# A change to a kernel

A Trainium2 kernel in raw Bass. Each change is traced through the code before it is run; then its result is given, and at the end why.

## The inputs

From the reference program:

~~~python
kernel_name = 'mk_conv_attn_hybrid_d2_conv_nchw96_2a633c'
~~~

The reference program's inputs, by name, type and shape:

~~~text
x: float32 [32, 96, 56, 56]
L0_conv_w1: float32 [576, 96, 1, 1]
L0_conv_g1: float32 [576]
L0_conv_b1: float32 [576]
L0_conv_w2: float32 [576, 1, 3, 3]
L0_conv_g2: float32 [576]
L0_conv_b2: float32 [576]
L0_conv_w3: float32 [96, 576, 1, 1]
L0_conv_g3: float32 [96]
L0_conv_b3: float32 [96]
L1_attn_w1: float32 [192, 96]
L1_attn_bn1_gamma: float32 [192]
L1_attn_bn1_beta: float32 [192]
L1_attn_bn1_mean: float32 [192]
L1_attn_bn1_var: float32 [192]
L1_attn_r: float32 [192, 192]
L1_attn_i: float32 [192, 192]
L1_attn_rb: float32 [192]
L1_attn_ib: float32 [192]
L1_attn_w2: float32 [96, 192]
L1_attn_bn2_gamma: float32 [96]
L1_attn_bn2_beta: float32 [96]
L1_attn_bn2_mean: float32 [96]
L1_attn_bn2_var: float32 [96]
L1_ffn_W1: float32 [384, 96]
L1_ffn_b1: float32 [384]
L1_ffn_W2: float32 [96, 384]
L1_ffn_b2: float32 [96]
~~~

## The kernel

This version passes the check below. Parts that the changes do not touch are left out, as marked.

~~~python
from contextlib import ExitStack
import numpy as np
import concourse.bass as bass
from concourse import mybir
ALU = mybir.AluOpType
ACT = mybir.ActivationFunctionType
AX = mybir.AxisListType
F32 = mybir.dt.float32
F16 = mybir.dt.float16
F8 = mybir.dt.float8e5
C = 96
PL = 576
GRP = 5
W = 56
TOK = W * W
PW = W + 2
ROWS = 8
CH = ROWS * W
# ... lines 19 to 22 left out
KH = W // 2 + 1
KP = 32
NJ = W // 2
TP = 2 * W
EPS = 1e-5
UN = PL // 64
SL = W // 2 + 1
QS = 7
QN = QS * W
NQ = TOK // QN
CS = 9
CN = CS * W
NP4 = NJ // 4
def wait_count(eng, sem, value):
    if isinstance(value, int) and value <= 0:
        return
    eng.wait_ge(sem, value)
def tables():
    n1, p2 = np.divmod(np.arange(TP), 2)
    k1 = np.arange(KH)
    t1 = np.zeros((TP, NJ, 2, 2, KP))
    t4 = np.zeros((2, 2, KP, NJ, W, 2))
    half = np.where((k1 == 0) | (k1 == KH - 1), 0.5, 1.0)[:, None]
    for j in range(NJ):
        for b in range(2):
# ... lines 48 to 52 left out
            n = 56 * np.arange(W) + 2 * j + b
# ... lines 54 to 56 left out
    k2 = np.arange(W)
    n2 = 2 * np.arange(NJ)[None, :] + np.arange(2)[:, None]
    th = 2 * np.pi * ((n2[:, :, None] * k2) % W) / W
    co, si = np.cos(th) / W, np.sin(th) / W
    g2 = np.zeros((2, 2, NJ, 2, W))
    g2[:, 0, :, 0], g2[:, 0, :, 1] = co, -si
    g2[:, 1, :, 0], g2[:, 1, :, 1] = si, co
    g3 = np.zeros((2, W, 2, 2, NJ))
# ... lines 65 to 72 left out
    return {
        "t1": t1.transpose(0, 1, 4, 2, 3).reshape(TP, NJ * 128).astype(f), "t4": t4.transpose(2, 0, 1, 3, 4, 5).reshape(128, NJ * TP).astype(f),
        "g2": g2.reshape(TP, TP).astype(f), "g3": g3.reshape(TP, TP).astype(f),
# ... lines 76 to 78 left out
def build(nc, x4, cw1, g1, b1, cw2, g2, b2, cw3, g3, b3, aw1, bn1g, bn1b, bn1m, bn1v, ar, ai, arb, aib,
# ... lines 80 to 91 left out
    with keep:
        def sb(name, shape, dt=F32, ctx=keep):
            return ctx.enter_context(nc.sbuf_tensor(name, shape, dt))
# ... lines 95 to 102 left out
        diag = sb("diag", [128, 2, 6])
# ... lines 104 to 122 left out
        def bn_finish(dve, link, mean, var, gamma, beta, al, out_s, out_b, tmp, s_var, s_std, base):
            link(nc.vector.tensor_scalar(tmp[0], var, al, al, ALU.mult, ALU.mult))
            nc.vector.tensor_scalar(tmp[0], tmp[0], EPS, None, ALU.add).then_inc(s_var, 1)
            dve.wait_ge(s_std, base + 1)
            link(nc.vector.reciprocal(tmp[1], tmp[0]))
            link(nc.vector.tensor_tensor(tmp[1], tmp[1], gamma, ALU.mult))
            link(nc.vector.tensor_scalar(out_s, tmp[1], al, None, ALU.mult))
            link(nc.vector.tensor_tensor(tmp[1], mean, out_s, ALU.mult))
            link(nc.vector.tensor_tensor(out_b, beta, tmp[1], ALU.subtract))
        st = ExitStack()
        with st:
# ... lines 134 to 194 left out
            for k, v in enumerate((ar, ai)):
                loads.append((diag[:, 0, k:k + 1], bass.AP(v.tensor, v.offset, [[H + 1, 128], [1, 1]])))
                for q in range(2):
                    loads.append((diag[64 * q:64 * q + 64, 1, k:k + 1],
                                  bass.AP(v.tensor, v.offset + 128 * (H + 1), [[H + 1, 64], [1, 1]])))
            for k, v in enumerate((arb, aib)):
                loads.append((diag[:, 0, 2 + k:3 + k], col(v)[0:128, :]))
                for q in range(2):
                    loads.append((diag[64 * q:64 * q + 64, 1, 2 + k:3 + k], col(v)[128:H, :]))
# ... lines 204 to 246 left out
            def _(dve):
# ... lines 248 to 259 left out
                for k, n in enumerate((C * PL, 9 * PL, C * PL)):
                    f = n // C
                    dve.wait_ge(s_abs, k + 1)
                    nc.vector.tensor_reduce(rows[:, 0:1], flat_abs[:, 0:f], AX.X, ALU.add).then_inc(s_rows, 1)
                    dve.wait_ge(s_tot, 2 * k + 1)
                    link(nc.vector.tensor_scalar(thr[:, k, 0:1], ps[0][:, 0:1], 1.0 / n, 0.7, ALU.mult, ALU.mult))
                    link(nc.vector.tensor_scalar(thr[:, k, 1:2], thr[:, k, 0:1], -1.0, None, ALU.mult))
                    link(nc.vector.tensor_scalar(flat_m[:, 0:f], flat_abs[:, 0:f], thr[0:C, k, 0:1], None, ALU.is_gt))
                    link(nc.vector.tensor_reduce(rows[:, 1:2], flat_m[:, 0:f], AX.X, ALU.add))
                    link(nc.vector.tensor_tensor(flat_m[:, 0:f], flat_m[:, 0:f], flat_abs[:, 0:f], ALU.mult))
                    nc.vector.tensor_reduce(rows[:, 2:3], flat_m[:, 0:f], AX.X, ALU.add).then_inc(s_rows, 1)
# ... lines 271 to 273 left out
                    link(nc.vector.tensor_tensor(alpha[:, k:k + 1], ps[1][:, 1:2], low[:, 1:2], ALU.mult))
                def ternary(dst, src, p, n, k):
                    link(nc.vector.tensor_scalar(low[0:p, 0:n], src, thr[0:p, k, 1:2], None, ALU.is_lt))
                    link(nc.vector.scalar_tensor_tensor(out=dst, in0=src, scalar=thr[0:p, k, 0:1], in1=low[0:p, 0:n],
                                                        op0=ALU.is_gt, op1=ALU.subtract))
# ... lines 279 to 284 left out
                nc.vector.tensor_scalar(abn[:, :, 3:4], abn[:, :, 3:4], EPS, None, ALU.add).then_inc(s_var, 1)
                dve.wait_ge(s_std, 1)
                for h in range(2):
                    g, b, m, v = (abn[:, h, k:k + 1] for k in range(4))
                    link(nc.vector.reciprocal(asc[:, 0, :], v))
                    link(nc.vector.tensor_tensor(asc[:, 1, :], asc[:, 0, :], g, ALU.mult))
                    link(nc.vector.tensor_scalar(aw1n[:, h, 0:C], aw1n[:, h, 0:C], asc[:, 1, :], None, ALU.mult))
                    link(nc.vector.tensor_reduce(asc[:, 2, :], aw1n[:, h, 0:C], AX.X, ALU.add))
                    link(nc.vector.tensor_scalar(asc[:, 2, :], asc[:, 2, :], 1.0 / C, None, ALU.mult))
                    link(nc.vector.tensor_scalar(aw1n[:, h, 0:C], aw1n[:, h, 0:C], asc[:, 2, :], None, ALU.subtract))
                    link(nc.vector.tensor_tensor(asc[:, 2, :], m, asc[:, 1, :], ALU.mult))
                    link(nc.vector.tensor_tensor(aw1n[:, h, C:C + 1], b, asc[:, 2, :], ALU.subtract))
                nc.vector.tensor_scalar(abn2[:, 3:4], abn2[:, 3:4], EPS, None, ALU.add).then_inc(s_var, 1)
# ... lines 298 to 300 left out
                link(nc.vector.tensor_tensor(asc[:, 1, :], asc[:, 0, :], g, ALU.mult))
                link(nc.vector.tensor_scalar(aw2n[:, :], aw2n[:, :], asc[:, 1, :], None, ALU.mult))
                link(nc.vector.tensor_tensor(asc[:, 2, :], m, asc[:, 1, :], ALU.mult))
                link(nc.vector.tensor_tensor(w2shift[:, :], b, asc[:, 2, :], ALU.subtract))
# ... lines 305 to 318 left out
                for k in range(2):
                    link(nc.vector.tensor_scalar(diag[:, :, 4 + k:5 + k], diag[:, :, 1 - k:2 - k], -1.0, None, ALU.mult))
        st = ExitStack()
        with st:
            xa = sb("xa", [C, 2, TOK], ctx=st)
            xT = sb("xT", [TP, 2, 4, C + 1], ctx=st)
# ... lines 325 to 329 left out
            tps = [st.enter_context(nc.psum_tensor(f"tps{k}", [TP, 4, 128], F32)) for k in range(2)]
# ... lines 331 to 355 left out
            def gram_tensor(pe, i):
                for m in range(2):
                    for g in range(NG + 1):
                        n = i * (2 * NG) + NG * m
                        if g < NG:
# ... lines 361 to 363 left out
                            for k in range(4):
                                at = (4 * g + k) * TP
                                ins = nc.tensor.transpose(tps[g % 2][:, k, 0:C], xa[:, m, at:at + TP], ident[0:C, 0:C])
# ... lines 367 to 391 left out
            def gram_scalar(act, i):
                for m in range(2):
                    for g in range(NG):
# ... lines 395 to 397 left out
                        nc.scalar.activation(xT[:, g % 2, :, 0:C], tps[g % 2][:, :, 0:C], ACT.Copy).then_inc(copied, 1)
# ... lines 399 to 406 left out
            def gram_vector(dve, i):
                for m in range(2):
                    dve.wait_ge(xt_used, i * (2 * NG) + NG * (m + 1))
                    dve.wait_ge(added, i * 2 + m)
                    nc.vector.tensor_tensor(gacc[:, :], gacc[:, :], gps[m][:, 0:C + 1], ALU.add).then_inc(added, 1)
            @block.vector
            def _(dve):
# ... lines 414 to 423 left out
                nc.vector.tensor_tensor(gacc[:, :], gacc[:, :], gps[0][:, 0:C + 1], ALU.add).then_inc(added, 1)
                dve.wait_ge(xt_used, 2 * NG)
                dve.wait_ge(added, 1)
                nc.vector.tensor_tensor(gacc[:, :], gacc[:, :], gps[1][:, 0:C + 1], ALU.add).then_inc(added, 1)
                for i in range(1, NP):
                    gram_vector(dve, i)
                for k, (a, n) in enumerate(((0, 512), (512, 64))):
                    dve.wait_ge(s_y, k + 1)
                    link(nc.vector.tensor_tensor(prod[:, a:a + n], t1e[:, a:a + n], yps[k][0:C, 0:n], ALU.mult))
# ... lines 433 to 437 left out
                link(nc.vector.tensor_scalar(mean, yps[0][:, 0:UN], 1.0 / COUNT, None, ALU.mult))
                link(nc.vector.tensor_scalar(var, yps[0][:, UN:2 * UN], 1.0 / COUNT, None, ALU.mult))
                link(nc.vector.tensor_tensor(gtmp[0][:, :], mean, mean, ALU.mult))
                link(nc.vector.tensor_tensor(var, var, gtmp[0][:, :], ALU.subtract))
# ... lines 442 to 444 left out
                for e in range(2):
                    link(nc.vector.tensor_scalar(s1m[:, e, :, :], s1[:, :, :], lane[:, 33 - e:34 - e], None, ALU.mult))
        st = ExitStack()
        with st:
            xin = sb("xin", [C, 2, TOK], ctx=st)
            xhi = sb("xhi", [C, 2, W, W], F16, ctx=st)
            xlo = sb("xlo", [C, 2, W, W], F16, ctx=st)
# ... lines 452 to 519 left out
            def conv1_tensor(pe, i, v):
# ... lines 521 to 525 left out
                for k in range(4):
                    for part in (xhi, xlo):
                        for q in range(4):
# ... lines 529 to 532 left out
                            else:
                                rows = slice(1 - y, W - y, W - 2)
                            cols = CN if k < 3 else 2 * W
# ... lines 536 to 539 left out
            def depthwise(pe, i, v):
# ... lines 541 to 544 left out
                for r in range(2):
# ... lines 546 to 548 left out
                    for part in (hhi, hlo):
                        for da in range(2):
                            for dx in range(3):
                                for g in range(2):
                                    half = slice(64 * g, 64 * g + 64)
                                    for j in range(2):
                                        a0 = QS * (2 * r + j) + da
                                        ins = nc.tensor.matmul(
                                            dw[64 * j:64 * j + 64, r, g, 0:QN],
                                            taps[half, u, da, dx, :, :].rearrange("p y c -> p (y c)"),
                                            part[half, s, a0:a0 + QS, dx:dx + W], start=(k == 0), stop=(k == 11))
# ... lines 560 to 587 left out
            def xhi_scalar(act, j, m, c):
# ... lines 589 to 591 left out
                nc.scalar.activation(to, xin[:, m, c * CH:c * CH + CH], ACT.Copy).then_inc(xhi_ready, 1)
            def xlo_pool(pool, j, m, c):
# ... lines 594 to 596 left out
                nc.gpsimd.tensor_tensor(to, xin[:, m, c * CH:c * CH + CH], hi, ALU.subtract).then_inc(xlo_ready, 1)
            def copy_first(act, i, v):
# ... lines 599 to 602 left out
                nc.scalar.activation(z2[:, v % 3, :, 0, :], dw[:, 0, :, 0:QN], ACT.Copy).then_inc(za_done, 1)
            def conv_scalar(act, i, before, more):
                for v in range(NV):
# ... lines 606 to 609 left out
                    src = c1[:, 0:3, 0:CN].rearrange("p k (a b) -> p k a b", b=W)
                    to = h32[:, s, 1:1 + 3 * CS, 1:1 + W].rearrange("p (k a) b -> p k a b", k=3)
                    nc.scalar.activation(to, src, ACT.Relu, bias=s1[:, 1, u:u + 1], scale=s1[:, 0, u:u + 1]
                                         ).then_inc(h_ready, 1)
                    act.wait_ge(c1_full, n * 4 + 4)
                    for e in range(2):
                        nc.scalar.activation(h32[:, s, (SL - 1) * e, 1:1 + W], c1[:, 3, W * e:W * e + W], ACT.Relu,
                                             bias=s1m[:, e, 1, u:u + 1], scale=s1m[:, e, 0, u:u + 1]
# ... lines 618 to 638 left out
            def conv_pool(pool, i, more):
                for v in range(NV):
# ... lines 641 to 647 left out
                    nc.gpsimd.tensor_tensor(to, h, hi, ALU.subtract).then_inc(lo_ready, 1)
# ... lines 649 to 679 left out
            def _(dve):
# ... lines 681 to 689 left out
                link(nc.vector.tensor_scalar(wv[:, 0, 0, :, :], w[:, :, 0, :], even, None, ALU.mult))
                link(nc.vector.tensor_scalar(wv[:, 0, 1, :, :], w[:, :, 0, :], odd, None, ALU.mult))
                link(nc.vector.tensor_scalar(wv[:, 1, 0, :, :], w[:, :, 2, :], even, None, ALU.mult))
                link(nc.vector.tensor_scalar(wv[:, 1, 1, :, :], w[:, :, 2, :], odd, None, ALU.mult))
                link(nc.vector.scalar_tensor_tensor(out=wv[:, 0, 0, :, :], in0=w[:, :, 1, :], scalar=odd,
                                                    in1=wv[:, 0, 0, :, :], op0=ALU.mult, op1=ALU.add))
                link(nc.vector.scalar_tensor_tensor(out=wv[:, 1, 1, :, :], in0=w[:, :, 1, :], scalar=even,
                                                    in1=wv[:, 1, 1, :, :], op0=ALU.mult, op1=ALU.add))
                one = lane[:, 0:32].unsqueeze(1).broadcast_to([128, UN * 3, 32])
                for da in range(2):
                    for y in range(2):
                        to = taps[:, :, da, :, y, :]
                        v = wv[:, da, y, :, :].unsqueeze(3).broadcast_to([128, UN, 3, 32])
                        nc.vector.tensor_tensor(to, one.rearrange("p (u x) c -> p u x c", u=UN), v,
                                                ALU.mult).then_inc(s_taps, 1)
# ... lines 705 to 717 left out
                link(nc.vector.tensor_tensor(sq, m, m, ALU.mult))
                nc.vector.tensor_tensor(e, e, sq, ALU.add).then_inc(s_mix, 1)
                dve.wait_ge(s_mixed, 1)
                link(nc.vector.tensor_scalar(mvt[:, :, :].rearrange("p t k -> p (t k)"), c1[:, 0, 0:2 * GRP], 0.25,
                                             None, ALU.mult))
                link(nc.vector.tensor_tensor(gtmp[0][:, :], mvt[:, :, 0], mvt[:, :, 0], ALU.mult))
                link(nc.vector.tensor_tensor(gtmp[0][:, :], mvt[:, :, 1], gtmp[0][:, :], ALU.subtract))
# ... lines 725 to 728 left out
        with st:
# ... lines 730 to 777 left out
            def project_scalar(act, i):
                for q in range(4):
                    for m in range(2):
                        act.wait_ge(ldm[q][m], i * 16 + 16)
                        for t in (2, 3, 0, 1):
                            v = z2m[:, q, 4 * m + t, :]
                            nc.scalar.activation(v, v, ACT.Relu, bias=s2[:, 1, t:t + 1], scale=s2[:, 0, t:t + 1]
                                                 ).then_inc(h2_ready, 1)
                    v = z2m[:, q, 8, :]
                    nc.scalar.activation(v, v, ACT.Relu, bias=s2[:, 1, 4:5], scale=s2[:, 0, 4:5]).then_inc(h2_ready, 1)
# ... lines 788 to 798 left out
            def _(pool):
                for n in range(4 * NP):
                    for m in range(2):
# ... lines 802 to 804 left out
                        nc.gpsimd.tensor_tensor(lo, h32, hi, ALU.subtract).then_inc(lo_ready, 1)
# ... lines 806 to 841 left out
            def project_vector(dve, i):
                for c in range(NQ):
# ... lines 844 to 846 left out
                    for m in range(2):
                        n = (i * NQ + c) * 2 + m + 1
                        bank = pps[(2 * c + m) % 8]
                        dve.wait_ge(p_full, n)
                        if c % 4 == 0 and m == 0:
                            wait_count(dve, stz[h], i * 32)
                        to = z3[:, h, m, c % 2, :].rearrange("p (a b) -> p a b", b=W)[:, o:o + 2 * QS - 1:2, :]
                        nc.vector.tensor_copy(to, bank[:, 0:QN].rearrange("p (a b) -> p a b", b=W)
                                              ).then_inc(z3_ready, 1)
                        nc.vector.bn_stats(stats[:, i, m, c * 6:c * 6 + 6], bank[:, 0:QN]).then_inc(s_stat, 1)
            @block.vector
            def _(dve):
                chain = [0]
                def link(ins):
                    chain[0] += 1
                    ins.then_inc(s_ch, 1)
                    dve.wait_ge(s_ch, chain[0])
                nc.vector.tensor_copy(w3h[:, :, :], w3T[:, 2:4, :]).then_inc(w3_ready, 1)
                for m in range(2):
                    split_vector(dve, 0, m)
                for i in range(NP):
                    project_vector(dve, i)
                dve.wait_ge(s_stat, NB * NQ)
                link(nc.vector.bn_aggr(mv[:, :], stats[:, :, :, :]))
                bn_finish(dve, link, mv[:, 0:1], mv[:, 1:2], bnp3[:, 0:1], bnp3[:, 1:2], alpha[0:C, 2:3],
                          s3[0:C, 0, :], s3[0:C, 1, :], (gtmp[0][:, :], gtmp[1][:, :]), s_var, s_std, 0)
        early.close()
        st = ExitStack()
        with st:
            tokens_stage(nc, st, NB, x, out, z3_d, t_d, a_d, c_d, t1_d, t4_d, g2_d, g3_d, mean_w, s3, w1a, w2p, w2q,
                         w2shift, diag, fq1, fq2, fqb1, fqb2, epsc)
NT = 2000
LAGS = 5
PLACES = {'load_in': (0, 143, 286, 429, 571, 714, 863),
 'act_bn3': (305, 464, 576, 733, 861, 1027, 1160),
 'pool_y': (325, 483, 595, 752, 880, 1046, 1179),
 'store_t': (1247,),
 'act_square1': (1674, 1957),
 'mean1': (1904, 2033),
 'square1': (1924, 2048),
 'act_mean1': (1946, 2066),
 'dve_var1': (1990, 2193),
 'act_std1': (2022, 2220),
 'row1': (2046, 2236),
 'w1': (2206, 2254, 2305, 2384, 2531, 2661, 2745, 2816, 2941, 2994, 3114, 3211, 3281, 3344),
 'dve_rstd1': (2233, 2279, 2326, 2404, 2626, 2686, 2772, 2894, 2962, 3019, 3149, 3236, 3302, 3366),
 'act_h': (2239, 2285, 2331, 2444, 2632, 2700, 2783, 2900, 2967, 3044, 3188, 3249, 3319, 3403),
 'stage1': (2270, 2400, 2547, 2599, 2761, 2832, 2888, 3010, 3142, 3227, 3297, 3360, 3435, 3531),
 'act_a': (2296, 2456, 2583, 2621, 2795, 2853, 2911, 3057, 3201, 3261, 3332, 3416, 3513, 3553),
 'store_a': (2469, 2634, 2883, 3070, 3274, 3429, 3566),
 'load_b': (3677, 3692, 3901, 4187),
# ... lines 898 to 903 stand in the diff
 'dve_wz': (4532, 4761, 4913, 5114, 5448, 5614, 5711, 5826),
 'stage3': (4584, 4780, 4979, 5167, 5498, 5628, 5736, 5840),
 'dve_c': (4675, 4802, 5055, 5241, 5546, 5653, 5795, 5862),
 'store_c': (4816, 5257, 5667, 5878),
 'load_d': (4916, 5472, 5766, 6038),
 'load_t': (5342, 5408, 5578, 5602, 5826, 5867, 6091),
 'stage4': (6191, 6239, 6291, 6369, 6421, 6516, 6568),
 'dve_residual': (6221, 6268, 6313, 6392, 6470, 6547, 6633),
 'act_square2': (6409, 6651),
 'mean2': (6439, 6680),
 'square2': (6458, 6695),
 'act_mean2': (6485, 6716),
 'dve_var2': (6511, 6779),
 'act_std2': (6537, 6810),
 'dve_rstd2': (6561, 6829),
 'spread_mean': (6798, 7195, 7481, 7755),
 'spread_rstd': (6961, 7248, 7552, 7798),
 'dve_centre': (6815, 6901, 7211, 7225, 7514, 7528, 7777),
 'dve_norm': (7025, 7041, 7276, 7290, 7567, 7581, 7813),
 'mlp1': (7060, 7066, 7112, 7134, 7140, 7163, 7318, 7324, 7381, 7387, 7433, 7456, 7611, 7617, 7646, 7653, 7708, 7714,
          7830, 7836, 7859),
 'act_h16': (7070, 7082, 7122, 7144, 7155, 7181, 7346, 7370, 7396, 7429, 7443, 7467, 7622, 7632, 7657, 7668, 7719,
             7730, 7840, 7851, 7869),
 'dve_bias1': (7086, 7096, 7156, 7165, 7173, 7203, 7362, 7384, 7417, 7462, 7471, 7481, 7636, 7646, 7671, 7683, 7733,
               7744, 7854, 7867, 7883),
 'dve_relu1': (7181, 7254, 7428, 7492, 7691, 7755, 7895),
 'mlp2': (7267, 7330, 7462, 7517, 7720, 7780, 7947),
 'act_o': (7289, 7358, 7485, 7539, 7743, 7802, 7993),
 'dve_bias2': (7308, 7374, 7542, 7561, 7791, 7832, 8020),
 'pool_out': (7317, 7382, 7551, 7577, 7800, 7841, 8029),
 'store_out': (8104,)}
def tokens_stage(nc, st, NB, x, out, z3_d, t_d, a_d, c_d, t1_d, t4_d, g2_d, g3_d, mean_w, s3, w1a, w2p, w2q, w2shift,
                 diag, fq1, fq2, fqb1, fqb2, epsc):
    def sb(name, shape, dt=F32):
        return st.enter_context(nc.sbuf_tensor(name, shape, dt))
    def sem(name):
        return st.enter_context(nc.semaphore(name))
    t1c = sb("t1c", [TP, NJ, 128])
    t4c = sb("t4c", [128, NJ, TP])
    g2c = sb("g2c", [TP, TP])
    g3c = sb("g3c", [TP, TP])
    row1 = sb("row1", [128, C])
    zin = sb("zin", [C, 3, CH])
    xin = sb("x_tok", [C, 3, CH])
    y = sb("y", [C + 1, 2, NJ, W, 2])
    sq = sb("sq", [C, 4, CH])
    m2a = sb("m2a", [128, CH])
    va = sb("va", [128, CH])
    rt = sb("rt", [TP, 2, 2, 1])
    h = sb("h", [TP, 2, 2 * H])
    a = sb("a", [128, 2, 4, H])
# ... lines 955 to 960 stand in the diff
    cc = sb("cc", [TP, 2, 8, C])
    d = sb("d", [128, NJ, C])
    tb = sb("tb", [C, TOK])
    m2b = sb("m2b", [128, CH])
    mrow = sb("mrow", [128, 2, CH])
    rrow = sb("rrow", [128, 2, CH])
    xc = sb("xc", [C, 2, CH])
    yq = sb("yq", [C, NCH, CH], F8)
    h16 = sb("h16", [128, 2, MT, CH], F16)
    hq = sb("hq", [128, 2, MT, CH], F8)
    o16 = sb("o16", [C, 4, CH], F16)
    onat = sb("onat", [C, W, W])
    WB, SB, X, CB, OB, L0, L1 = [
        st.enter_context(nc.psum_tensor(f"bank_{k}", [128, n, 512], F32))
        for k, n in (("w1", 1), ("s1", 1), ("x", 2), ("c", 1), ("o", 1), ("l0", 1), ("l1", 1))]
    LL = (L0, L1)
    xs = X[:, :, :].rearrange("p a (s c) -> p (a s) c", c=128)
    s_const, s_init, s_settled = sem("tables_loaded"), sem("constants_set"), sem("settled")
    ld_in = [sem(f"loaded_in{k}") for k in range(3)]
    bn3_done, y_done, st_t = sem("bn3_done"), sem("y_done"), sem("t_stored")
    sq1_done, sum1_full, m1_done, var1_done, max1_done, std1_done, ld_row = (
        sem(k) for k in ("ln1_squared", "ln1_sums", "ln1_mean2", "ln1_var", "ln1_var_max", "ln1_std", "ln1_row"))
    w1_full, rt_done, h_done, s1_full, a_done = (
        sem(k) for k in ("w1_done", "rstd_tokens", "h_done", "stage1_done", "a_copied"))
    st_a = [sem(f"a_stored{k}") for k in range(NP4)]
    ld_b = [sem(f"loaded_b{k}") for k in range(4)]
    x_full, ace_done, s0_done, sd_done, s1p_done, d1_done, r_done, z_done = (
        sem(k) for k in ("spectrum", "spectrum_scaled", "sum_real", "diff_real", "sum_imag", "diff_imag", "relu_plus",
                         "z_done"))
    w2_full, wz_done, s3_full, c_done = (sem(k) for k in ("w2_done", "wz_copied", "stage3_done", "c_copied"))
    st_c = [sem(f"c_stored{k}") for k in range(2)]
    ld_d, ld_t, ld_t6 = sem("loaded_d"), sem("loaded_t"), sem("loaded_t_last")
    s4_full, t2_done = sem("stage4_done"), sem("t2_done")
    sq2_done, sum2_full, mr_done, m2_done, var2_done, max2_done, std2_done, rs_done = (
        sem(k) for k in ("ln2_squared", "ln2_sums", "ln2_mean", "ln2_mean2", "ln2_var", "ln2_var_max", "ln2_std",
                         "ln2_rstd"))
    bm_full, xc_done, br_full, yq_done = (sem(k) for k in ("mean_spread", "centred", "rstd_spread", "normed"))
    f1_full, h16_done, hb_done, hq_done, f2_full, o_done, ob_done, out_done, st_out = (
        sem(k) for k in ("mlp1_done", "mlp1_copied", "mlp1_biased", "mlp1_quantised", "mlp2_done", "mlp2_copied",
                         "mlp2_biased", "out_done", "out_stored"))
    block = st.enter_context(nc.Block())
    NG = NJ // 2
    XG = ((0, 0, 8), (1, 0, 8), (0, 8, 8), (0, 16, 8), (1, 8, 7), (0, 24, 5))
    K_OF = ((0, 8), (8, 8), (16, 8), (24, 5))
    at = PLACES
    def here(s, name, live):
        return [(at[name].index(s + NT * lag), lag) for lag in range(len(live))
                if live[lag] and s + NT * lag in at[name]]
    def exists(image):
        return not isinstance(image, int) or image < NB
    def chunks_of(r):
# ... lines 1012 to 1017 left out
        for tau in range(NB + LAGS - 1):
# ... lines 1019 to 1035 left out
    def load_b(sp, f, k):
# ... lines 1037 to 1041 left out
        k0, n = K_OF[k]
        src = a_d[f, 4 * k0:4 * (k0 + n)].rearrange("(k q) j c -> (q j) k c", q=4)
        sp.dma_start(bt[:, k0:k0 + n, :], src).then_inc(ld_b[k], 16)
# ... lines 1045 to 1111 left out
        ins.then_inc(sum1_full, 1)
    def mean2_tensor(pe, b, r):
        if r == 1:
            pe.wait_ge(var2_done, b * 2 + 1)
            pe.wait_ge(mr_done, b * 2 + 1)
        elif exists(b + 2):
            pe.wait_ge(var1_done, (b + 2) * 2 + 2)
        else:
            wait_count(pe, h16_done, b * NCH * MT)
        pe.wait_ge(t2_done, b * NCH + min(4 * r + 4, NCH))
        for q, c in enumerate(chunks_of(r)):
            nc.tensor.matmul(L0[32 * q:32 * q + 32, 0, 0:CH], mean_w[:, 0:32], tb[:, c * CH:c * CH + CH],
                             start=True, stop=True)
    def square2_tensor(pe, b, r):
        pe.wait_ge(sq2_done, b * 2 + r + 1)
        for q, c in enumerate(chunks_of(r)):
            ins = nc.tensor.matmul(L1[32 * q:32 * q + 32, 0, 0:CH], mean_w[:, 0:32], sq[:, q, :], start=True, stop=True)
        ins.then_inc(sum2_full, 1)
    def spread_tensor(pe, b, p, rows, full):
        for c in pair_of(p):
            r, q = c // 4, c % 4
            ins = nc.tensor.matmul(LL[c % 2][0:C, 0, 0:CH], row1[32 * q:32 * q + 1, :], rows[32 * q:32 * q + 1, r, :],
                                   start=True, stop=True)
            ins.then_inc(full, 1)
    def spread_mean_tensor(pe, b, p):
        if p == 0:
            pe.wait_ge(var2_done, b * 2 + 2)
            pe.wait_ge(mr_done, b * 2 + 2)
        else:
            pe.wait_ge(h16_done, (b * NCH + 2 * p) * MT)
        pe.wait_ge(mr_done, b * 2 + p // 2 + 1)
        settled(pe)
        spread_tensor(pe, b, p, mrow, bm_full)
    def spread_rstd_tensor(pe, b, p):
        pe.wait_ge(rs_done, b * 2 + p // 2 + 1)
        pe.wait_ge(xc_done, b * NCH + min(2 * p + 2, NCH))
        settled(pe)
        spread_tensor(pe, b, p, rrow, br_full)
    def mlp1_tensor(pe, b, k):
        c, q = divmod(k, MT)
        if q == 0 and c % 2 == 0:
            pe.wait_ge(yq_done, b * NCH + min(c + 2, NCH))
        elif k % (2 * MT) >= 2:
            pe.wait_ge(h16_done, b * NCH * MT + k - 1)
        settled(pe)
        nc.tensor.matmul(LL[k % 2][:, 0, 0:CH], fq1[:, 128 * q:128 * q + 128], yq[:, c, :],
                         start=True, stop=True).then_inc(f1_full, 1)
    def spectrum_tensor(pe, m, g):
        wide, k0, n = XG[g]
        if wide:
            for k in ((0, 1), (2, 3))[k0 // 8]:
# ... lines 1163 to 1169 stand in the diff
                    k1 = min(2 * (k0 + s) + e, KH - 1)
                    ins = nc.tensor.matmul(xs[64 * e:64 * e + 64, s, 0:TP], bt[:, k1, 128:192], g2c[:, :],
                                           start=True, stop=True)
            else:
                ins = nc.tensor.matmul(xs[:, s, 0:TP], bt[:, k0 + s, 0:128], g2c[:, :], start=True, stop=True)
        ins.then_inc(x_full, 1)
    def w2_tensor(pe, m, u):
        pe.wait_ge(z_done, m * 12 + 2 * (2, 2, 3, 3, 5, 5, 6, 6)[u])
        wait_count(pe, c_done, m * 8 + u)
        for j, k1 in enumerate(ks_of(u)):
            o, e = CB[0:TP, 0, j * C:j * C + C], k1 % 2
            nc.tensor.matmul(o, zp[:, k1 // 8 % 2, k1 % 8, :], w2p[:, :], start=True, stop=False)
            ins = nc.tensor.matmul(o, zq[:, k1 // 2 % 8, :], w2q[:, e * C:e * C + C], start=False, stop=True)
        ins.then_inc(w2_full, 1)
    def stage3_tensor(pe, m, u):
        w = len(ks_of(u)) * C
        pe.wait_ge(wz_done, m * 8 + u + 1)
        nc.tensor.matmul(CB[0:TP, 0, 0:w], g3c[:, :], wz[:, u % 2, 0:w], start=True, stop=True).then_inc(s3_full, 1)
    def stage4_tensor(pe, b, c):
        if c == 0:
            pe.wait_ge(ld_d, b * 64 + 64)
            wait_count(pe, o_done, b * NCH)
        else:
            pe.wait_ge(t2_done, b * NCH + c)
        for k in range(4):
            j = 4 * c + k
            ins = nc.tensor.matmul(OB[0:C, 0, k * TP:k * TP + TP], d[:, j, :], t4c[:, j, :], start=True, stop=True)
        ins.then_inc(s4_full, 1)
    def mlp2_tensor(pe, b, c):
        if c == 0:
            pe.wait_ge(t2_done, b * NCH + NCH)
        else:
            pe.wait_ge(o_done, b * NCH + c)
        pe.wait_ge(hq_done, b * NCH + c + 1)
        settled(pe)
        for q in range(MT):
            ins = nc.tensor.matmul(OB[0:C, 0, 0:CH], fq2[:, q, :], hq[:, c % 2, q, :], start=(q == 0),
                                   stop=(q == MT - 1))
        ins.then_inc(f2_full, 1)
    def w1_tensor(pe, f, par, g):
        if g in (0, 8):
            pe.wait_ge(ld_row, f * 16 * NCH + (64 if g == 0 else 112))
        wait_count(pe, h_done, (f * NG + g) * 2)
        for e in range(2):
            ins = nc.tensor.matmul(WB[0:TP, 0, e * (H + 1):(e + 1) * (H + 1)],
                                   y[:, par, 2 * g + e, :, :].rearrange("p a b -> p (a b)"), w1a[:, :],
                                   start=True, stop=True)
        ins.then_inc(w1_full, 1)
    def stage1_tensor(pe, f, g):
        pe.wait_ge(h_done, (f * NG + g + 1) * 2)
        wait_count(pe, a_done, f * NG + g)
        for e in range(2):
            ins = nc.tensor.matmul(SB[:, 0, e * H:e * H + H], t1c[:, 2 * g + e, :], h[:, g % 2, e * H:e * H + H],
                                   start=True, stop=True)
        ins.then_inc(s1_full, 1)
    def tensor_turn(pe, tau, par, live):
        for s in range(NT):
            for p, lag in here(s, "spread_mean", live):
                spread_mean_tensor(pe, tau - lag, p)
            for p, lag in here(s, "spread_rstd", live):
                spread_rstd_tensor(pe, tau - lag, p)
            for k, lag in here(s, "mlp1", live):
                mlp1_tensor(pe, tau - lag, k)
            for g, lag in here(s, "spectrum", live):
                spectrum_tensor(pe, tau - lag, g)
            for c, lag in here(s, "stage4", live):
                stage4_tensor(pe, tau - lag, c)
            for r, lag in here(s, "mean1", live):
                mean1_tensor(pe, tau - lag, (par + lag) % 2, r)
            for r, lag in here(s, "square1", live):
                square1_tensor(pe, tau - lag, r)
            for r, lag in here(s, "mean2", live):
                mean2_tensor(pe, tau - lag, r)
            for r, lag in here(s, "square2", live):
                square2_tensor(pe, tau - lag, r)
            for c, lag in here(s, "mlp2", live):
                mlp2_tensor(pe, tau - lag, c)
            for u, lag in here(s, "w2", live):
                w2_tensor(pe, tau - lag, u)
            for u, lag in here(s, "stage3", live):
                stage3_tensor(pe, tau - lag, u)
            for g, lag in here(s, "stage1", live):
                stage1_tensor(pe, tau - lag, g)
            for g, lag in here(s, "w1", live):
                w1_tensor(pe, tau - lag, (par + lag) % 2, g)
    @block.tensor
    def _(pe):
        pe.wait_ge(s_const, 64)
        pe.wait_ge(s_init, 2)
        turns(pe, tensor_turn)
    def scaled_scalar(act, m, g):
        wide, k0, n = XG[g]
        re = xs[:, 0:n, 0:W]
        act.wait_ge(x_full, m * 6 + g + 1)
        wait_count(act, z_done, (m * 6 + g - 1) * 2)
        nc.scalar.activation(dm_t[:, g % 2, 0, 0:n, :], re, ACT.Identity, bias=diag[:, wide, 2:3],
# ... lines 1266 to 1271 stand in the diff
        act.wait_ge(s1p_done, m * 6 + g + 1)
        v = sp_t[:, g % 2, :, 0:n, :]
        nc.scalar.activation(v, v, ACT.Relu).then_inc(r_done, 1)
    def h16_scalar(act, b, k):
        c, q = divmod(k, MT)
        act.wait_ge(f1_full, b * NCH * MT + k + 1)
        if q == 0:
            wait_count(act, hq_done, b * NCH + c - (0 if c == 0 else 1))
        nc.scalar.activation(h16[:, c % 2, q, :], LL[k % 2][:, 0, 0:CH], ACT.Copy).then_inc(h16_done, 1)
    def o16_scalar(act, b, c):
        act.wait_ge(f2_full, b * NCH + c + 1)
        wait_count(act, out_done, b * NCH + c - min(c, 3))
        nc.scalar.activation(o16[:, c % 4, :], OB[0:C, 0, 0:CH], ACT.Copy).then_inc(o_done, 1)
    def std1_scalar(act, f, r):
        w = 32 * len(chunks_of(r))
        act.wait_ge(max1_done, f * 2 + r + 1)
        nc.scalar.activation(va[0:w, :], va[0:w, :], ACT.Sqrt, bias=epsc[0:w, :]).then_inc(std1_done, 1)
    def std2_scalar(act, b, r):
        w = 32 * len(chunks_of(r))
        act.wait_ge(max2_done, b * 2 + r + 1)
        nc.scalar.activation(rrow[0:w, r, :], rrow[0:w, r, :], ACT.Sqrt, bias=epsc[0:w, :]).then_inc(std2_done, 1)
    def squares1_scalar(act, f, par, r):
        cs = chunks_of(r)
        act.wait_ge(y_done, f * NCH + NCH)
        wait_count(act, sum1_full, f * 2 + r)
        if r == 0:
            wait_count(act, sum2_full, (f - 2) * 2)
        rows = y[0:C, par, 4 * cs[0]:4 * cs[-1] + 4, :, :].rearrange("p j a b -> p (j a b)")
        to = sq[:, 0:len(cs), :].rearrange("p q c -> p (q c)")
        nc.scalar.activation(to, rows, ACT.Square).then_inc(sq1_done, 1)
    def squares2_scalar(act, b, r):
        cs = chunks_of(r)
        act.wait_ge(t2_done, b * NCH + cs[-1] + 1)
        if r == 1:
            act.wait_ge(sum2_full, b * 2 + 1)
        elif exists(b + 2):
            act.wait_ge(sum1_full, (b + 2) * 2 + 2)
        else:
            wait_count(act, sum2_full, b * 2)
        to = sq[:, 0:len(cs), :].rearrange("p q c -> p (q c)")
        nc.scalar.activation(to, tb[:, cs[0] * CH:(cs[-1] + 1) * CH], ACT.Square).then_inc(sq2_done, 1)
    def mean1_scalar(act, f, r):
        w = 32 * len(chunks_of(r))
        act.wait_ge(sum1_full, f * 2 + r + 1)
        wait_count(act, var1_done, f * 2 + r)
        nc.scalar.activation(m2a[0:w, :], L0[0:w, 0, 0:CH], ACT.Square).then_inc(m1_done, 1)
    def mean2_scalar(act, b, r):
        w = 32 * len(chunks_of(r))
        act.wait_ge(sum2_full, b * 2 + r + 1)
        wait_count(act, bm_full, b * NCH)
        nc.scalar.activation(mrow[0:w, r, :], L0[0:w, 0, 0:CH], ACT.Copy).then_inc(mr_done, 1)
        wait_count(act, var2_done, b * 2 + r)
        nc.scalar.activation(m2b[0:w, :], L0[0:w, 0, 0:CH], ACT.Square).then_inc(m2_done, 1)
    def a_scalar(act, f, par, g):
# ... lines 1326 to 1331 left out
                wait_count(act, st_a[p + 5], f * 16)
        k = g % 2 * 2
        nc.scalar.activation(a[:, (par + p) % 2, k:k + 2, :],
                             SB[:, 0, 0:2 * H].rearrange("p (b c) -> p b c", b=2), ACT.Copy).then_inc(a_done, 1)
    def h_scalar(act, f, g):
        act.wait_ge(rt_done, f * NG + g + 1)
        wait_count(act, s1_full, f * NG + g - 1)
        for e in range(2):
            nc.scalar.activation(h[:, g % 2, e * H:e * H + H], WB[0:TP, 0, e * (H + 1):e * (H + 1) + H], ACT.Relu,
                                 scale=rt[:, g % 2, e, :]).then_inc(h_done, 1)
    def bn3_scalar(act, n, c):
        k, per = c % 3, 3 if c % 3 == 0 else 2
        act.wait_ge(ld_in[k], (n * per + c // 3 + 1) * 32)
        nc.scalar.activation(zin[:, k, :], zin[:, k, :], ACT.Identity, bias=s3[0:C, 1, :],
                             scale=s3[0:C, 0, :]).then_inc(bn3_done, 1)
    def scalar_turn(act, tau, par, live):
        for s in range(NT):
            for r, lag in here(s, "act_std1", live):
                std1_scalar(act, tau - lag, r)
            for r, lag in here(s, "act_std2", live):
                std2_scalar(act, tau - lag, r)
            for c, lag in here(s, "act_o", live):
                o16_scalar(act, tau - lag, c)
            for k, lag in here(s, "act_h16", live):
                h16_scalar(act, tau - lag, k)
            for r, lag in here(s, "act_square1", live):
                squares1_scalar(act, tau - lag, (par + lag) % 2, r)
            for g, lag in here(s, "act_scaled", live):
                scaled_scalar(act, tau - lag, g)
            for g, lag in here(s, "act_relu", live):
                relu_scalar(act, tau - lag, g)
            for g, lag in here(s, "act_a", live):
                a_scalar(act, tau - lag, (par + lag) % 2, g)
            for g, lag in here(s, "act_h", live):
                h_scalar(act, tau - lag, g)
            for r, lag in here(s, "act_mean1", live):
                mean1_scalar(act, tau - lag, r)
            for r, lag in here(s, "act_mean2", live):
                mean2_scalar(act, tau - lag, r)
            for r, lag in here(s, "act_square2", live):
                squares2_scalar(act, tau - lag, r)
            for c, lag in here(s, "act_bn3", live):
                bn3_scalar(act, tau - lag, c)
    @block.scalar
    def _(act):
        turns(act, scalar_turn)
    def prep_pool(pool, n, par, c):
        pool.wait_ge(bn3_done, n * NCH + c + 1)
        if c == 0:
            wait_count(pool, w1_full, (n - 1) * NG)
            wait_count(pool, st_t, (n - 1) * 16)
# ... lines 1383 to 1388 stand in the diff
            wait_count(pool, st_out, b * 16)
        to = onat[:, :, 8 * c:8 * c + 8].rearrange("p a (j b) -> p j a b", b=2)
        v, o = (q.rearrange("p (j a b) -> p j a b", j=4, b=2) for q in (tb[:, c * CH:c * CH + CH], o16[:, c % 4, :]))
        nc.gpsimd.tensor_tensor(to, v, o, ALU.add).then_inc(out_done, 1)
    def pool_turn(pool, tau, par, live):
# ... lines 1394 to 1399 stand in the diff
    def _(pool):
# ... lines 1401 to 1415 stand in the diff
        dve.wait_ge(d1_done, m * 6 + g + 1)
        dve.wait_ge(sd_done, m * 6 + g + 1)
        wait_count(dve, w2_full, m * 8 - 8 + (6, 8, 8, 10, 12, 12)[g])
        to = zq if wide else zp[:, k0 // 8 % 2, :, :]
        for k, op in ((0, ALU.add), (1, ALU.subtract)):
            nc.vector.scalar_tensor_tensor(out=to[:, 0:n, W * k:W * k + W], in0=dm_t[:, g % 2, k, 0:n, :], scalar=0.0,
                                           in1=sp_t[:, g % 2, k, 0:n, :], op0=ALU.max, op1=op).then_inc(z_done, 1)
    def var_vector(dve, v, m2, w, var_done, max_done, count):
        nc.vector.tensor_tensor(v, L1[0:w, 0, 0:CH], m2[0:w, :], ALU.subtract).then_inc(var_done, 1)
        dve.wait_ge(var_done, count)
        nc.vector.tensor_scalar(v, v, 0.0, None, ALU.max).then_inc(max_done, 1)
    def bias1_vector(dve, b, k):
        c, q = divmod(k, MT)
        dve.wait_ge(h16_done, b * NCH * MT + k + 1)
        v = h16[:, c % 2, q, :]
        nc.vector.tensor_scalar(v, v, fqb1[:, q:q + 1], None, ALU.add).then_inc(hb_done, 1)
    def relu1_vector(dve, b, c):
        n = b * NCH + c
        dve.wait_ge(hb_done, n * MT + MT)
        wait_count(dve, f2_full, n - (0 if c == 0 else 1))
        settled(dve)
        nc.vector.tensor_scalar(hq[:, c % 2, :, :], h16[:, c % 2, :, :], 0.0, None, ALU.max,
                                saturate=False).then_inc(hq_done, 1)
    def bias2_vector(dve, b, c):
        v = o16[:, c % 4, :]
        dve.wait_ge(o_done, b * NCH + c + 1)
        nc.vector.tensor_scalar(v, v, fqb2[:, :], None, ALU.add).then_inc(ob_done, 1)
    def rstd1_vector(dve, f, g):
        dve.wait_ge(w1_full, f * NG + g + 1)
        wait_count(dve, h_done, (f * NG + g - 1) * 2)
        stds = WB[0:TP, 0, 0:2 * (H + 1)].rearrange("p (b c) -> p b c", b=2)[:, :, H:H + 1]
        nc.vector.reciprocal(rt[:, g % 2, :, :], stds).then_inc(rt_done, 1)
    def centre_vector(dve, b, c):
        dve.wait_ge(bm_full, b * NCH + c + 1)
        wait_count(dve, yq_done, b * NCH + c - 1)
        nc.vector.tensor_tensor(xc[:, c % 2, :], tb[:, c * CH:c * CH + CH], LL[c % 2][0:C, 0, 0:CH],
                                ALU.subtract).then_inc(xc_done, 1)
    def norm_vector(dve, b, c):
        dve.wait_ge(br_full, b * NCH + c + 1)
        dve.wait_ge(xc_done, b * NCH + c + 1)
        if c < 2:
            wait_count(dve, f1_full, b * NCH * MT)
        settled(dve)
        nc.vector.tensor_tensor(yq[:, c, :], xc[:, c % 2, :], LL[c % 2][0:C, 0, 0:CH], ALU.mult,
                                saturate=False).then_inc(yq_done, 1)
    def residual_vector(dve, b, c):
        if c == 0:
            dve.wait_ge(ld_t, (b + 1) * 16 * (NCH - 1))
        elif c == NCH - 1:
            dve.wait_ge(ld_t6, (b + 1) * 16)
        dve.wait_ge(s4_full, b * NCH + c + 1)
        v = tb[:, c * CH:c * CH + CH]
        nc.vector.scalar_tensor_tensor(out=v, in0=OB[0:C, 0, 0:CH], scalar=w2shift[:, :], in1=v, op0=ALU.add,
                                       op1=ALU.add).then_inc(t2_done, 1)
# ... lines 1470 to 1483 left out
    def wz_vector(dve, m, u):
# ... lines 1485 to 1487 left out
        nc.vector.tensor_copy(wz[:, u % 2, 0:w], CB[0:TP, 0, 0:w]).then_inc(wz_done, 1)
    def cc_vector(dve, m, u):
# ... lines 1490 to 1493 left out
        k0 = u % 2 * 4
        nc.vector.tensor_copy(cc[:, k % 2, k0:k0 + n4, :],
                              CB[0:TP, 0, 0:n4 * C].rearrange("p (k c) -> p k c", k=n4)).then_inc(c_done, 1)
# ... lines 1497 to 1552 left out
~~~

## The check

Each version is built for the chip and then run in the instruction-level simulator with its race detector on. The run must end, and the outputs must be finite and agree with the reference within bounds. A version can fail by a data race, a semaphore race, a deadlock, NaN or inf, wrong values, a read of memory that it has not written, or a refusal by the build. The simulator fills memory that was never written with NaN and refuses most reads of bytes that still belong to an earlier tile.

## Change 1, to the kernel above

~~~diff
--- before.py
+++ after.py
@@ -898,6 +898,7 @@
  'spectrum': (3861, 3995, 4323, 4618, 4907, 5029),
  'act_scaled': (3910, 4039, 4372, 4679, 4947, 5091),
  'dve_real': (3935, 4127, 4412, 4705, 4969, 5312),
+ 'pool_imag': (3929, 4060, 4400, 4700, 4960, 5110),
  'act_relu': (4002, 4174, 4506, 4752, 5011, 5379),
  'dve_fold': (4027, 4238, 4646, 4926, 5125, 5398),
  'w2': (4475, 4707, 4851, 5070, 5391, 5570, 5667, 5811),
@@ -955,6 +956,7 @@
     bt = sb("bt", [TP, KH, H])
     sp_t = sb("s_plus", [128, 2, 2, 8, W])
     dm_t = sb("d_minus", [128, 2, 2, 8, W])
+    im_t = sb("imag_scaled", [128, 2, 8, W])
     zp = sb("zp", [128, 2, 8, TP])
     zq = sb("zq", [128, 8, TP])
     wz = sb("wz", [TP, 2, 4 * C])
@@ -1163,7 +1165,8 @@
                 pe.wait_ge(ld_b[k], m * 16 + 16)
         else:
             pe.wait_ge(ld_b[k0 // 8], m * 16 + 16)
-        wait_count(pe, sd_done, m * 6 + g)
+        wait_count(pe, ace_done, (m * 6 + g) * 3)
+        wait_count(pe, d1_done, m * 6 + g)
         for s in range(n):
             if wide:
                 for e in range(2):
@@ -1266,6 +1269,8 @@
                              scale=diag[:, wide, 0:1]).then_inc(ace_done, 1)
         nc.scalar.activation(dm_t[:, g % 2, 1, 0:n, :], re, ACT.Identity, bias=diag[:, wide, 3:4],
                              scale=diag[:, wide, 1:2]).then_inc(ace_done, 1)
+        nc.scalar.activation(im_t[:, g % 2, 0:n, :], xs[:, 0:n, W:TP], ACT.Copy,
+                             scale=diag[:, wide, 0:1]).then_inc(ace_done, 1)
     def relu_scalar(act, m, g):
         wide, k0, n = XG[g]
         act.wait_ge(s0_done, m * 6 + g + 1)
@@ -1383,6 +1388,13 @@
         to = y[0:C, par, :, ROWS * c:ROWS * c + ROWS, :].rearrange("p j a b -> p a j b")
         v, xv = (q[:, c % 3, :].rearrange("p (a j b) -> p a j b", a=ROWS, b=2) for q in (zin, xin))
         nc.gpsimd.tensor_tensor(to, v, xv, ALU.add).then_inc(y_done, 1)
+    def imag_pool(pool, m, g):
+        wide, k0, n = XG[g]
+        pool.wait_ge(ace_done, (m * 6 + g) * 3 + 3)
+        wait_count(pool, z_done, (m * 6 + g - 1) * 2)
+        v, im = dm_t[:, g % 2, 1, 0:n, :], im_t[:, g % 2, 0:n, :]
+        nc.gpsimd.tensor_tensor(sp_t[:, g % 2, 1, 0:n, :], v, im, ALU.add).then_inc(s1p_done, 1)
+        nc.gpsimd.tensor_tensor(v, v, im, ALU.subtract).then_inc(sd_done, 1)
     def out_pool(pool, b, c):
         pool.wait_ge(ob_done, b * NCH + c + 1)
         if c == 0:
@@ -1394,6 +1406,8 @@
         for s in range(NT):
             for c, lag in here(s, "pool_y", live):
                 prep_pool(pool, tau - lag, (par + lag) % 2, c)
+            for g, lag in here(s, "pool_imag", live):
+                imag_pool(pool, tau - lag, g)
             for c, lag in here(s, "pool_out", live):
                 out_pool(pool, tau - lag, c)
     @block.gpsimd
@@ -1401,15 +1415,14 @@
         turns(pool, pool_turn)
     def real_vector(dve, m, g):
         wide, k0, n = XG[g]
-        dve.wait_ge(ace_done, (m * 6 + g + 1) * 2)
+        dve.wait_ge(ace_done, (m * 6 + g) * 3 + 3)
         wait_count(dve, z_done, (m * 6 + g - 1) * 2)
         im = xs[:, 0:n, W:TP]
-        for k, plus, sums, diffs in ((0, 1, s0_done, d1_done), (1, 0, s1p_done, sd_done)):
-            v = dm_t[:, g % 2, k, 0:n, :]
-            nc.vector.scalar_tensor_tensor(out=sp_t[:, g % 2, k, 0:n, :], in0=im, scalar=diag[:, wide, plus:plus + 1],
-                                           in1=v, op0=ALU.mult, op1=ALU.add).then_inc(sums, 1)
-            nc.vector.scalar_tensor_tensor(out=v, in0=im, scalar=diag[:, wide, 4 + k:5 + k], in1=v, op0=ALU.mult,
-                                           op1=ALU.add).then_inc(diffs, 1)
+        v = dm_t[:, g % 2, 0, 0:n, :]
+        nc.vector.scalar_tensor_tensor(out=sp_t[:, g % 2, 0, 0:n, :], in0=im, scalar=diag[:, wide, 1:2], in1=v,
+                                       op0=ALU.mult, op1=ALU.add).then_inc(s0_done, 1)
+        nc.vector.scalar_tensor_tensor(out=v, in0=im, scalar=diag[:, wide, 4:5], in1=v, op0=ALU.mult,
+                                       op1=ALU.add).then_inc(d1_done, 1)
     def fold_vector(dve, m, g):
         wide, k0, n = XG[g]
         dve.wait_ge(r_done, m * 6 + g + 1)
~~~

### Trace

1. The hunks in order.
- `PLACES` gains `'pool_imag'` with six places.
- New SBUF tensor `im_t`, [128, 2, 8, W] fp32.
- `spectrum_tensor`: the wait on `sd_done` becomes waits on `ace_done` at `(m*6+g)*3` and `d1_done` at `m*6+g`. It guards PSUM `X` (view `xs`).
- `scaled_scalar`: a third activation, `ACT.Copy` of `xs[:, 0:n, W:TP]` into `im_t` with `scale=diag[:, wide, 0:1]`, a third `ace_done` increment.
- New `imag_pool`: reads `dm_t[..,1]` and `im_t`, writes `sp_t[..,1]` and `dm_t[..,1]`, increments `s1p_done` and `sd_done`.
- `pool_turn` calls `imag_pool`.
- `real_vector`: waits `ace_done` at `(m*6+g)*3+3`, keeps only k = 0 (`s0_done`, `d1_done`).

2. Counts, with n = m*6+g. ScalarE increments `ace_done` three times per group, so it stands at 3n+3 after group n. n=0: pool and vector wait 3, the tensor engine waits 0 (skipped). n=1: pool and vector wait 6, tensor waits 3 and `d1_done` 1. n=5: 18, tensor 15 and 5. n=6 (m=1, g=0): 21, tensor 18 and 6. `s1p_done` and `sd_done` get one increment per group from GpSimd alone, `s0_done` and `d1_done` one from VectorE alone. Each wait falls on a whole multiple of three, and each semaphore has a single incrementing engine.

3. PSUM `X`. Does the tensor engine overwrite `xs` for group n while group n-1 is read? The readers are three activations (done at `ace_done` = 3n) and two vector instructions, the last of which increments `d1_done` to n. Both waits stand in `spectrum_tensor`. ScalarE and VectorE on the same banks: `real_vector` waits for 3n+3, which includes the new third read, and ScalarE for n+1 waits `x_full`, which follows `d1_done` n+1. GpSimd never touches `xs`; its operands `dm_t`, `im_t`, `sp_t` are all SBUF, as the Trainium skill, "PSUM — Partial Sum Buffer", requires of that engine. No two engines share the banks at once.

4. `im_t` and the slots. `im_t[:, g%2, 0:n, :]` is written by ScalarE and read by the pool over the same `0:n` after `ace_done` 3n+3. Reuse: ScalarE at n+2 waits `z_done` ≥ (n+1)*2, meaning `fold_vector` for n has finished, and that fold waited `sd_done` n+1, the pool's last read of `im_t` and last write of `dm_t[..,1]`. The pool's write of `sp_t[..,1]` waits `z_done` ≥ (n-1)*2, the fold of n-2 that last read the slot. Size: 2*8*56*4 = 3584 bytes per partition; the total cannot be formed from the printed lines.

5. Values. The old k = 1 computed `sp = im*diag[0] + v` and `v = im*diag[5] + v`. `diag[:, :, 4+k] = -diag[:, :, 1-k]` gives `diag[5] = -diag[0]`. The new code has `im_t = diag[0]*im`, `sp = v + im_t`, `v = v - im_t`: the same arithmetic up to one rounding. The kept k = 0 uses columns 1 and 4, as `plus = 1` and `4 + 0` did.

6. The new activation's operands. It is `ACT.Copy` with a per-partition pointer scale and no bias, PSUM in, SBUF out. The Trainium skill, "ScalarE activation tables: per-element evaluation and per-set limits", says Copy gets its own operand handling in the compiler back end, and does not say that a pointer scale is refused. The printed lines show no refusal; this stays a small open risk for the build.

7. Deadlock across turns. A place p runs lag p // 2000 at step p % 2000. GpSimd issues in place order, so each `pool_imag` place must come after what it waits for. Against `act_scaled`: 3910<3929, 4039<4060, 4372<4400, 4679<4700, 4947<4960, 5091<5110. Against the fold of g-2: g=2 needs 4027<4400, g=3 needs 4238<4700, g=4 needs 4646<4960, g=5 needs 4926<5110; g=0, 1 need the earlier image's folds at 5125-2000 and 5398-2000. Its waiters come later: `act_relu` 4002, 4174, 4506, 4752, 5011, 5379 and `dve_fold` after those. The tensor engine's new waits point at `act_scaled` g-1 and `dve_real` g-1. g=5 `dve_real` is at 5312, and the next image's `spectrum` g=0 is at 3861+2000 = 5861. `dve_real` 4127 precedes `spectrum` 4323, 4969 precedes 5029. Every new wait points backwards in place order, so no cycle forms. The body of `turns` is left out; 3929 and 5110 use lags 1 and 2, inside `LAGS = 5`.

8. Neighbours on GpSimd. The two new instructions:
`nc.gpsimd.tensor_tensor(sp_t[...], v, im, ALU.add).then_inc(s1p_done, 1)`
`nc.gpsimd.tensor_tensor(v, v, im, ALU.subtract).then_inc(sd_done, 1)`
The first reads `v = dm_t[:, g%2, 1, 0:n, :]`, the second writes it, and no wait on `s1p_done` stands between them. Is this write after read ordered? The Trainium skill, "GPSIMD Engine Reference", warns that consecutive Pool instructions are no barrier between the eight cores: completion gates only what waits on the semaphore. It also says that core k serves partitions 16k to 16k+15 of every instruction and starts the next instruction once its own share is finished. Here both instructions cover partitions 0 to 127 and are elementwise, so each byte of `v` is read and then written by one and the same core: core 0 partitions 0-15, core 7 partitions 112-127. The warning concerns a read of partitions written by a different core, which does not occur. The second instruction does not read what the first wrote, since `sp_t` is not its input. The per-core order speaks for it on the stated behaviour; no semaphore closes it.

9. Other neighbours. `prep_pool` and `out_pool` touch `y`, `zin`, `xin`, `onat`, `tb`, `o16`, disjoint from the new operands. On ScalarE the third activation writes `im_t`, which its neighbours neither read nor write. `relu_scalar` rewrites both halves of `sp_t` after waiting `s0_done` and `s1p_done` at n+1, and the pool's second instruction does not touch `sp_t`. VectorE works on half 0 of `dm_t` and `sp_t` while the pool works on half 1: disjoint bytes.

10. Removed waits. The tensor engine no longer waits on `sd_done`; it guarded only `xs`, now covered in step 3. `fold_vector` still waits `r_done`, `d1_done` and `sd_done` at n+1, covering the writers of `dm_t`.

11. Weighing. Counts, PSUM order, slot reuse, values and place order all close. The riskiest new access is the in-place write of `v` in `imag_pool` straight after its read, with no wait between them; its cross-engine sides are closed by `pool.wait_ge(ace_done, (m * 6 + g) * 3 + 3)` and `dve.wait_ge(sd_done, m * 6 + g + 1)`. Next come the pointer scale on `ACT.Copy` and the 3584 added bytes. No fault follows from the printed lines, so the forecast is a pass, with a race report on that pair as the main alternative.

Verdict before the run: it passes the check (chance of passing: 57 in 100).

### Result

The version passed the check. It also gave the right result on a Trainium2 chip.

## Why change 1 passed

A near version failed with a data race:

~~~text
PsumBankConflict: PSUM bank conflict (core 0): DVE READ(bank_x) and the earlier Activation READ(bank_x) both use PSUM bank 2, partitions 0-31, and nothing orders them: the earlier instruction is Activation instruction #2250 and engine DVE is only synchronized with Activation instructions through #2248.
Prior Instruction I-77032 : ACT Activation out=[dt.float32@imag_scaled_set:[[896, 128], [1, 448]]] in=[dt.float32@bank_x_set+56:[[1024, 128], [128, 8], [1, 56]], 0, dt.float32@diag_set:[[12, 128], [1, 1]], 0] func=ActivationFunctionType.Copy  update:S[spectrum_scaled]++1
[cut]
~~~

From that version to this one:

~~~diff
--- before.py
+++ after.py
@@ -1416,5 +1416,5 @@
     def real_vector(dve, m, g):
         wide, k0, n = XG[g]
-        dve.wait_ge(ace_done, (m * 6 + g) * 3 + 1)
+        dve.wait_ge(ace_done, (m * 6 + g) * 3 + 3)
         wait_count(dve, z_done, (m * 6 + g - 1) * 2)
         im = xs[:, 0:n, W:TP]
~~~

The easiest place to break was PSUM tensor `X`, viewed as `xs`. The change gives ScalarE a third read of it per group, the `ACT.Copy` into `im_t`, while `real_vector` still reads `xs[:, 0:n, W:TP]` on VectorE. The line that keeps them apart is `dve.wait_ge(ace_done, (m * 6 + g) * 3 + 3)`: VectorE starts only after all three activations of the group have completed.

The near version waited for `* 3 + 1`. That covers the data VectorE needs, `dm_t[:, g % 2, 0, 0:n, :]`, written by the first activation, but leaves two ScalarE reads of `xs` unordered. The message shows this: DVE is synchronized through #2248, two short of #2250, and the prior instruction I-77032 is the Copy into `imag_scaled`. Both accesses are reads of `bank_x`, bank 2, partitions 0-31.

The rule comes from the Trainium skill, "PSUM — Partial Sum Buffer": two engines on one bank and quadrant at once collide, reads against reads included, with an error status and wrong data. The message agrees with it. In the original kernel the wait `(m * 6 + g + 1) * 2` covered both activations of the group. The near version on a chip: not run.

The trace in hindsight. Step 3 decided it: the wait for 3n+3 covers the third ScalarE read of `xs` before VectorE reads the same banks. Step 7 rested on the left-out body of `turns`; step 4 could not form the space total. The result settles the doubts of steps 4, 6 and 8: the added 3584 bytes per partition fit, the pointer scale on `ACT.Copy` builds, and the read then in-place write of `v` in `imag_pool` drew no race report and gave right values in the chip run. Step 11 ranked that GpSimd pair riskiest; the near version's run shows the PSUM wait was a sharp edge that it did not list.

To carry over. When a change adds a ScalarE read of a PSUM tensor that VectorE also reads, check that VectorE's wait count covers ScalarE's last read of those banks, not only the instruction whose output it needs. Two reads of one bank and quadrant by different engines must be ordered.
